# A change to a kernel

A Trainium2 kernel in raw Bass. Each change is traced through the code before it is run; then its result is given, and at the end why.

## The inputs

From the reference program:

~~~python
kernel_name = 'mk_decoder_postln_d2_seqx_r8_c4d401'
~~~

The reference program's inputs, by name, type and shape:

~~~text
x: float32 [16, 128, 128]
ctx_1024: float32 [16, 128, 128]
L0_attn_past_states: float32 [2, 1, 256, 128]
L0_attn_Wq: float32 [128, 128]
L0_attn_bq: float32 [128]
L0_attn_Wk: float32 [128, 128]
L0_attn_bk: float32 [128]
L0_attn_Wv: float32 [128, 128]
L0_attn_bv: float32 [128]
L0_attn_Wo: float32 [128, 128]
L0_attn_bo: float32 [128]
L0_attn_Wrq: float32 [128, 128]
L0_attn_brq: float32 [128]
L0_attn_Wrk: float32 [128, 128]
L0_attn_brk: float32 [128]
L0_attn_Wrv: float32 [128, 128]
L0_attn_brv: float32 [128]
L0_attn_Wg: float32 [256, 128]
L0_attn_bg: float32 [128]
L0_xattn_Wq: float32 [128, 128]
L0_xattn_bq: float32 [128]
L0_xattn_Wk: float32 [128, 128]
L0_xattn_bk: float32 [128]
L0_xattn_Wv: float32 [128, 128]
L0_xattn_bv: float32 [128]
L0_xattn_Wo: float32 [128, 128]
L0_xattn_bo: float32 [128]
L0_ffn_centroids: float32 [16, 128]
L0_ffn_expert_biases: float32 [16]
L0_ffn_Wr: float32 [16, 128, 128]
L0_ffn_br: float32 [16, 128]
L0_ffn_Ws: float32 [2, 128, 128]
L0_ffn_bs: float32 [2, 128]
L1_attn_g: float32 [1]
L1_attn_uv_w: float32 [640, 128]
L1_attn_gamma: float32 [2, 128]
L1_attn_beta: float32 [2, 128]
L1_attn_w_rel: float32 [255]
L1_attn_o_w: float32 [128, 256]
L1_attn_res_scale: float32 [128]
L1_xattn_Wq: float32 [128, 128]
L1_xattn_Wk: float32 [128, 128]
L1_xattn_Wv: float32 [128, 128]
L1_ffn_Wg: float32 [8, 128]
L1_ffn_ln_scale: float32 [8, 128]
L1_ffn_ln_bias: float32 [8, 128]
L1_ffn_W1: float32 [8, 128, 32]
L1_ffn_b1: float32 [8, 32]
L1_ffn_W2: float32 [8, 32, 128]
L1_ffn_b2: float32 [8, 128]
~~~

## The kernel

This version passes the check below. Parts that the changes do not touch are left out, as marked.

~~~python
from contextlib import ExitStack
import numpy as np
import concourse.bass as bass
from concourse import mybir
F32 = mybir.dt.float32
BF16 = mybir.dt.bfloat16
ALU = mybir.AluOpType
ACT = mybir.ActivationFunctionType
AX_X = mybir.AxisListType.X
P = 128
B = 16
NH, HD = 16, 8
# ... lines 13 to 19 left out
NE = 16
# ... lines 21 to 25 left out
def has(i, back):
    return not isinstance(i, int) or i >= back
def cap(v, most=B):
    return min(v, most) if isinstance(v, int) else v
def pipelined(eng, stages, count=B):
    deepest = max(lag for lag, _ in stages)
    peel = deepest + 2 + deepest % 2
    def step(n, parity):
        for lag, stage in stages:
            i = n - lag
            if not isinstance(i, int) or 0 <= i < count:
                stage(i, (parity - lag) % 2)
    for n in range(min(peel, count)):
        step(n, n)
    if peel < count:
        with eng.Fori(peel // 2, count // 2) as half:
            step(half * 2, 0)
            step(half * 2 + 1, 1)
    for n in range(count, count + deepest):
        step(n, n)
# ... lines 46 to 65 left out
    def after(self, name, count):
        return self[name], self.counted[name] + count
class Chip:
    pass
def declare(nc, ctx):
# ... lines 71 to 149 left out
    c.rest = sb("rest", [P, 2, 2 * P])
# ... lines 151 to 201 left out
    c.probs1_T = late([P, 2, P])
    c.small = late([P, 2, 4])
    c.choice = late([P, 3 * 8])
    c.mask = sb("mask", [P, 2, P], BF16)
    c.mask_T = late([P, 2, P], BF16)
    c.hid = late([P, 2, 2, P])
    c.masked = late([P, 2, 2, P])
    c.banks = ctx.enter_context(nc.psum_tensor("banks", [P, 8, 512], F32))
    c.misc = c.banks[:, 0, :]
    c.ctx_bank = c.banks[:, 1, :]
    c.max_banks = [c.banks[:, 2, :], c.banks[:, 3, :]]
    c.score_banks = [c.banks[:, 4, :], c.banks[:, 5, :]]
    c.score_pairs = [c.banks[:, 4:6, :].rearrange("p a b -> p (a b)"), c.banks[:, 6:8, :].rearrange("p a b -> p (a b)")]
    c.turn_bank = c.banks[:, 6, :]
    c.proj_bank = c.banks[:, 7, :]
    c.sem = s = Signals(lambda name: ctx.enter_context(nc.semaphore(name)))
    s.own("load_", "past self rest")
    s.own("set_", "memset bias")
    s.own("past_", "proj k v hi rest mid lo turned kt")
    s.own("self_", "x0 x1")
    s.own("cross_", "x0 x1")
    s.own("one_", "kv0 kv1")
    s.own("rq_", "hi rest mid lo turned qt")
    s.own("rec_", "maxprod max negmax max_turned max_rows score exp pv ctx o_turned recip norm ctx_sum "
                  "ctx_turned ctx_t out_pair gate_prod tanh gate diff mixed mix out_turned y stats")
    s.own("prep_", "a b c d")
    s.own("tables_", "gau")
    s.own("store_", "norm out")
    s.share([
        ("self_", "proj qk v hi rest mid lo q_turned k_turned qt kt maxprod*4 max*4 max_turned max_rows score*4 exp*4 "
                  "pv*4 ctx o_turned recip norm ctx_turned ctx_t out out_T keep rq_proj rq"),
        ("cross_", "proj qk v hi rest mid lo q_turned k_turned qt kt maxprod*4 max*4 max_turned max_rows score*4 "
                   "exp*4 pv*4 ctx o_turned recip norm ctx_turned ctx_t out out_T keep x_norm x_turned x_t stats"),
        ("moe_", "x_norm keep x_turned x_t logits_prod logits gate=%d shifted=1 exp=1 gates_turned=2 gates_t=2 "
                 "gate_rows*4 scaled*4 prod*4 out_t=4 out_turned=4 out=4 stats=4" % GATE_STEPS),
        ("gau_", "x_norm keep x_turned x_t proj base silu turn turn2 half rope qk biased kernel av h out_prod "
                 "out stats"),
        ("one_", "x_norm keep x_turned x_t proj qkv score max bias probs recip turned probs_t pv out stats"),
        ("top_", "x_norm keep x_turned x_t logits_prod logits choice*4 mask turned mask_t rows hidden gelu masked "
                 "out_prod out stats"),
    ])
    s.share([("ln%d_" % n, "var=7 std=1 rstd=1 scale2=1 aux=7 aux_std=1" if n == 3 else
              "var=7 std=1 rstd=1 scale2=1 aux=6 aux_std=1" if n == 5 else
              "var=7 std=1 rstd=1 scale2=0 aux=0 aux_std=0") for n in range(1, 7)])
    return c
Q_HI, Q_MID, Q_LO = slice(2, 5), slice(1, 6, 4), slice(0, 1)
K_HI, K_MID, K_LO = slice(0, 3), slice(3, 6, 2), slice(4, 5)
def slots(parts, which):
    return parts.rearrange("p j (s w) -> p j s w", s=SLOTS)[:, :, which, :]
def spread(x, n):
    return x.rearrange("p (j w) -> p j w", j=NJ).unsqueeze(2).broadcast_to([P, NJ, n, 2 * HD])
def pairs(x):
    return x.rearrange("p (j w) -> p j w", j=NJ)
def one_slot(parts, which):
    return parts.rearrange("p j (s w) -> p j s w", s=SLOTS)[:, :, which, :]
def lags(ph):
    return (1, 2, 3, 4) if ph == "cross_" else (0, 1, 2, 3)
def attention_pe(c, pe, ph):
    nc, s = c.nc, c.sem
    cross = ph == "cross_"
    A, Bs, C, D = lags(ph)
    misc_read = "out" if cross else "rq"
    def project(i, u):
        pe.wait_ge(*s.after(ph + "x%d" % u, (i - u) * 8 + 16))
        if cross:
            pe.wait_ge(*s.after(ph + "x_t", i + 1))
            nc.tensor.matmul(c.proj_bank[:, P:3 * P], c.kv_T[:, u, :], c.w_xkv[:, :], start=True, stop=True)
            nc.tensor.matmul(c.proj_bank[:, 0:P], c.x_T[:, u, :], c.w_xq[:, :],
                             start=True, stop=True).then_inc(s[ph + "proj"], 1)
            return
        if has(i, 1):
            pe.wait_ge(*s.after(ph + "v", i))
        nc.tensor.matmul(c.proj_bank[:, 0:3 * P], c.x_T[:, u, :], c.w_qkv[:, :],
                         start=True, stop=True).then_inc(s[ph + "proj"], 1)
    def turn_x(i, u):
        pe.wait_ge(*s.after(ph + "x_norm", i + 1))
        if has(i, 1):
            pe.wait_ge(*s.after(ph + "v", i))
        nc.tensor.transpose(c.proj_bank[:, 3 * P:4 * P], c.x_n[:, u, :], c.ident_f[:, :]).then_inc(s[ph + "x_turned"], 1)
    def turn_q(i, u):
# ... lines 282 to 289 stand in the diff
        last.then_inc(s[ph + "q_turned"], 1)
    def turn_k(i, u):
        pe.wait_ge(*s.after(ph + "qt", i + 1))
        for j in range(NJ):
            last = nc.tensor.transpose(c.turn_bank.bitcast(BF16)[0:ROWS, j * P:(j + 1) * P],
                                       c.parts[:, u, 1, j, :], c.ident_b[:, :])
        last.then_inc(s[ph + "k_turned"], 1)
    def max_scores(k):
        def stage(i, u):
            if k == 0:
                pe.wait_ge(*s.after(ph + "qt", i + 1))
                pe.wait_ge(*s.after(ph + "kt", i + 1))
            if k >= 2 or has(i, 1):
                pe.wait_ge(*s.after(ph + "max", i * 4 + (k - 1)))
            for j in (2 * k, 2 * k + 1):
                last = nc.tensor.matmul(c.max_banks[k % 2][:, (j % 2) * PAIR:(j % 2 + 1) * PAIR],
                                        c.QT[0:ROWS, u, j, :], c.KT[0:ROWS, u, 2 * j:2 * j + 2, :],
                                        start=True, stop=True)
            last.then_inc(s[ph + "maxprod"], 1)
        return stage
    def turn_max(i, u):
        pe.wait_ge(*s.after(ph + "max", i * 4 + 4))
        if has(i, 2):
            pe.wait_ge(*s.after(ph + misc_read, i - 1))
        nc.tensor.transpose(c.misc.bitcast(BF16)[ROWS:P, 0:P], c.negmax[:, u, :], c.ident_b[:, :])\
            .then_inc(s[ph + "max_turned"], 1)
    def scores(k):
        def stage(i, u):
            if k == 0:
                pe.wait_ge(*s.after(ph + "max_rows", i + 1))
            if k >= 2 or has(i, 1):
                pe.wait_ge(*s.after(ph + "exp", i * 4 + (k - 1)))
            for q in range(4):
                h = 4 * k + q
                last = nc.tensor.matmul(c.score_banks[k % 2][:, q * P:(q + 1) * P], c.KT[:, u, h, :],
                                        c.QT[:, u, h // 2, :], start=True, stop=True)
            last.then_inc(s[ph + "score"], 1)
        return stage
    def values(k):
        def stage(i, u):
            pe.wait_ge(*s.after(ph + "exp", i * 4 + k + 1))
            if k == 0 and has(i, 1):
                pe.wait_ge(*s.after(ph + "ctx", i))
            for q in range(4):
                last = nc.tensor.matmul(c.ctx_bank[HV * q:HV * (q + 1), k * P:(k + 1) * P],
                                        c.V[:, u, 4 * k + q, :], c.probs[:, k, q * P:(q + 1) * P],
                                        start=True, stop=True)
            last.then_inc(s[ph + "pv"], 1)
        return stage
    def turn_ctx(i, u):
        pe.wait_ge(*s.after(ph + "ctx", i + 1))
        pe.wait_ge(*s.after(ph + "max_rows", cap(i + 2)))
        if has(i, 1):
            pe.wait_ge(*s.after(ph + misc_read, i))
        for g in range(4):
            last = nc.tensor.transpose(c.misc[:, g * P:(g + 1) * P], c.o_T[:, u, g * P:(g + 1) * P],
                                       c.ident_f[:, :])
        last.then_inc(s[ph + "o_turned"], 1)
    def turn_norm(i, u):
        pe.wait_ge(*s.after(ph + "norm", i + 1))
        nc.tensor.transpose(c.misc[:, 0:P], c.ctx[:, u, :], c.ident_f[:, :]).then_inc(s[ph + "ctx_turned"], 1)
    def project_out(i, u):
        pe.wait_ge(*s.after(ph + "ctx_t", i + 1))
        if cross:
            nc.tensor.matmul(c.misc[:, 0:P], c.ctx_T[:, u, :], c.w_xo[:, :],
                             start=True, stop=True).then_inc(s[ph + "out_T"], 1)
            return
        nc.tensor.matmul(c.misc[:, 0:P], c.w_o[:, :], c.ctx_T[:, u, :],
                         start=True, stop=True).then_inc(s[ph + "out_T"], 1)
    def project_rq(i, u):
        pe.wait_ge(*s.after(ph + "out", i + 1))
        nc.tensor.matmul(c.misc[:, 0:P], c.out_Ts[:, u, :], c.w_rq[:, :],
# ... lines 362 to 376 stand in the diff
    A, Bs, C, D = lags(ph)
    def high(i, u):
        act.wait_ge(*s.after(ph + "qk", i + 1))
        if has(i, 2):
            act.wait_ge(*s.after(ph + "k_turned", i - 1))
        nc.scalar.copy(slots(c.parts[:, u, 0], Q_HI), spread(c.qk[:, u, 0:P], 3))
        nc.scalar.copy(slots(c.parts[:, u, 1], K_HI), spread(c.qk[:, u, P:2 * P], 3)).then_inc(s[ph + "hi"], 1)
    def middle(i, u):
        act.wait_ge(*s.after(ph + "rest", i + 1))
        nc.scalar.copy(slots(c.parts[:, u, 0], Q_MID), spread(c.rest[:, u, 0:P], 2))
        nc.scalar.copy(slots(c.parts[:, u, 1], K_MID), spread(c.rest[:, u, P:2 * P], 2)).then_inc(s[ph + "mid"], 1)
    def exp(k):
        def stage(i, u):
            act.wait_ge(*s.after(ph + "score", i * 4 + k + 1))
            if has(i, 1):
                act.wait_ge(*s.after(ph + "pv", i * 4 + (k - 3)))
            nc.scalar.activation(c.probs[:, k, 0:4 * P], c.score_banks[k % 2], ACT.Exp,
                                 scale=HEAD_SCALE).then_inc(s[ph + "exp"], 1)
        return stage
    def copy_q(i, u):
        act.wait_ge(*s.after(ph + "q_turned", i + 1))
        if has(i, 2):
            act.wait_ge(*s.after(ph + "score", i * 4 - 4))
        nc.scalar.copy(c.QT[0:ROWS, u], c.turn_bank.bitcast(BF16)[0:ROWS, :]
                       .rearrange("p (j t) -> p j t", j=NJ)).then_inc(s[ph + "qt"], 1)
    def copy_ctx(i, u):
        act.wait_ge(*s.after(ph + "pv", i * 4 + 4))
        if has(i, 2):
            act.wait_ge(*s.after(ph + "o_turned", i - 1))
        nc.scalar.copy(c.o_T[:, u, :], c.ctx_bank).then_inc(s[ph + "ctx"], 1)
    def copy_norm(i, u):
        act.wait_ge(*s.after(ph + "ctx_turned", i + 1))
        if has(i, 2):
            act.wait_ge(*s.after(ph + "out_T", i - 1))
        nc.scalar.copy(c.ctx_T[:, u, :], c.misc[:, 0:P]).then_inc(s[ph + "ctx_t"], 1)
    def copy_out(i, u):
        act.wait_ge(*s.after(ph + "out_T", i + 1))
        if has(i, 2):
            act.wait_ge(*s.after(ph + "rq_proj", i - 1))
            act.wait_ge(*s.after(ph + "keep", i - 1))
        nc.scalar.activation(c.out_Ts[:, u, :], c.misc[:, 0:P], ACT.Identity, bias=c.b_o[:, 0:1])\
            .then_inc(s[ph + "out"], 1)
    def copy_x(i, u):
        act.wait_ge(*s.after(ph + "x_turned", i + 1))
        if has(i, 2):
            act.wait_ge(*s.after(ph + "proj", i - 1))
        nc.scalar.copy(c.x_T[:, u, :], c.proj_bank[:, 3 * P:4 * P]).then_inc(s[ph + "x_t"], 1)
    def high_rq(i, u):
        act.wait_ge(*s.after("self_rq", i + 1))
        if has(i, 2):
            act.wait_ge(*s.after("rq_turned", i - 1))
        nc.scalar.copy(slots(c.rq_parts[:, u], Q_HI),
                       spread(c.rq[:, at(i), :].rearrange("p a d -> p (a d)"), 3)).then_inc(s["rq_hi"], 1)
    def middle_rq(i, u):
        act.wait_ge(*s.after("rq_rest", i + 1))
        nc.scalar.copy(slots(c.rq_parts[:, u], Q_MID), spread(c.rq_rest[:, u, :], 2)).then_inc(s["rq_mid"], 1)
    def copy_rq(i, u):
        act.wait_ge(*s.after("rq_turned", i + 1))
        nc.scalar.copy(c.rQT[0:ROWS, :, bass.ds(i * P, P)],
                       c.turn_bank.bitcast(BF16)[0:ROWS, :].rearrange("p (j t) -> p j t", j=NJ)).then_inc(s["rq_qt"], 1)
    if cross:
# ... lines 438 to 446 stand in the diff
    A, Bs, C, D = lags(ph)
    bias = c.b_xqkv if cross else c.b_qkv
    def add_bias(i, u):
        dve.wait_ge(*s.after(ph + "proj", i + 1))
        if has(i, 2):
            dve.wait_ge(*s.after(ph + "hi", i - 1))
        nc.vector.tensor_tensor(c.qk[:, u, :], c.proj_bank[:, 0:2 * P], bias[:, 0:2 * P], ALU.add)\
            .then_inc(s[ph + "qk"], 1)
    def add_v_bias(i, u):
        if has(i, 2):
            dve.wait_ge(*s.after(ph + "pv", i * 4 - 4))
        nc.vector.tensor_tensor(c.V[:, u, :, 0:HD], c.proj_bank[:, 2 * P:3 * P].rearrange("p (h d) -> p h d", h=NH),
                                bias[:, 2 * P:3 * P].rearrange("p (h d) -> p h d", h=NH), ALU.add)\
            .then_inc(s[ph + "v"], 1)
    def rest(i, u):
        dve.wait_ge(*s.after(ph + "hi", i + 1))
        if has(i, 2):
            dve.wait_ge(*s.after(ph + "mid", i - 1))
        both = c.parts[:, u].rearrange("p g j (s w) -> p (g j) s w", s=SLOTS)[:, :, 2, :]
        nc.vector.tensor_tensor(c.rest[:, u].rearrange("p (j w) -> p j w", w=2 * HD),
                                c.qk[:, u].rearrange("p (j w) -> p j w", w=2 * HD), both, ALU.subtract)\
            .then_inc(s[ph + "rest"], 1)
    def low(i, u):
        dve.wait_ge(*s.after(ph + "mid", i + 1))
        nc.vector.tensor_tensor(one_slot(c.parts[:, u, 0], 0), pairs(c.rest[:, u, 0:P]),
                                one_slot(c.parts[:, u, 0], 5), ALU.subtract)
        nc.vector.tensor_tensor(one_slot(c.parts[:, u, 1], 4), pairs(c.rest[:, u, P:2 * P]),
                                one_slot(c.parts[:, u, 1], 5), ALU.subtract).then_inc(s[ph + "lo"], 1)
    def copy_k(i, u):
        dve.wait_ge(*s.after(ph + "k_turned", i + 1))
        if has(i, 2):
            dve.wait_ge(*s.after(ph + "score", i * 4 - 4))
        src = c.turn_bank.bitcast(BF16)[0:ROWS, :].rearrange("p (j t) -> p j t", j=NJ)
        dst = c.KT[0:ROWS, u].rearrange("p (j two) t -> p two j t", two=2)
        nc.vector.tensor_scalar(dst[:, 0], src, c.head_mask[0:ROWS, 0:1], None, ALU.mult)
        nc.vector.tensor_scalar(dst[:, 1], src, c.head_mask[0:ROWS, 1:2], None, ALU.mult).then_inc(s[ph + "kt"], 1)
    def maximum(k):
        def stage(i, u):
            dve.wait_ge(*s.after(ph + "maxprod", i * 4 + k + 1))
            if k == 0 and has(i, 2):
                dve.wait_ge(*s.after(ph + "max_turned", i - 1))
            nc.vector.tensor_reduce(c.negmax[:, u, 4 * k:4 * k + 4],
                                    c.max_banks[k % 2].rearrange("p (h t) -> p h t", h=4), AX_X, ALU.max,
                                    negate=True).then_inc(s[ph + "max"], 1)
        return stage
    def max_rows(i, u):
        dve.wait_ge(*s.after(ph + "max_turned", i + 1))
        if has(i, 2):
            dve.wait_ge(*s.after(ph + "score", i * 4 - 4))
        nc.vector.tensor_copy(c.QT[ROWS:P, u], c.misc.bitcast(BF16)[ROWS:P, 0:P].unsqueeze(1)
                              .broadcast_to([P - ROWS, NJ, P])).then_inc(s[ph + "max_rows"], 1)
    def normalise(i, u):
        dve.wait_ge(*s.after(ph + "o_turned", i + 1))
        turned = c.misc.rearrange("p (h v) -> p h v", h=NH)
        nc.vector.reciprocal(c.recip[:, u, :], turned[:, :, HD]).then_inc(s[ph + "recip"], 1)
        dve.wait_ge(*s.after(ph + "recip", i + 1))
        if has(i, 2):
            dve.wait_ge(*s.after(ph + "ctx_turned", i - 1))
        nc.vector.scalar_tensor_tensor(c.ctx[:, u, :].rearrange("p (h d) -> p h d", h=NH), turned[:, :, 0:HD],
                                       2.0 if cross else 1.0,
                                       c.recip[:, u, :].unsqueeze(2).broadcast_to([P, NH, HD]), ALU.mult, ALU.mult)\
            .then_inc(s[ph + "norm"], 1)
    def add_rq_bias(i, u):
        dve.wait_ge(*s.after(ph + "rq_proj", i + 1))
        nc.vector.tensor_tensor(c.rq[:, at(i), :].rearrange("p a d -> p (a d)"), c.misc[:, 0:P], c.b_rq[:, :],
                                ALU.add).then_inc(s[ph + "rq"], 1)
    def norm_x(i, u):
        if has(i, 2):
            dve.wait_ge(*s.after(ph + "x_turned", i - 1))
            dve.wait_ge(*s.after(ph + "keep", i - 1))
        nc.vector.tensor_scalar(c.x_n[:, u, :], c.Y[:, at(i), :].rearrange("p a d -> p (a d)"),
                                c.mean[:, at(i)], c.rstd[:, at(i)], ALU.subtract, ALU.mult)\
            .then_inc(s[ph + "x_norm"], 1)
    def add_out(i, u):
        dve.wait_ge(*s.after(ph + "out_T", i + 1))
        dve.wait_ge(*s.after(ph + "keep", i + 1))
        y = c.Y[:, at(i), :].rearrange("p a d -> p (a d)")
        nc.vector.tensor_tensor(y, c.misc[:, 0:P], y, ALU.add).then_inc(s[ph + "out"], 1)
    def statistics(i, u):
        dve.wait_ge(*s.after(ph + "out", i + 1))
        nc.vector.bn_stats(c.ln_raw[:, at(i), :].rearrange("p a q -> p (a q)"),
                           c.Y[:, at(i), :].rearrange("p a d -> p (a d)")).then_inc(s[ph + "stats"], 1)
    def rest_rq(i, u):
        dve.wait_ge(*s.after("rq_hi", i + 1))
        if has(i, 2):
            dve.wait_ge(*s.after("rq_mid", i - 1))
        nc.vector.tensor_tensor(pairs(c.rq_rest[:, u, :]), c.rq[:, at(i), :].rearrange("p a (j w) -> p (a j) w", j=NJ),
                                one_slot(c.rq_parts[:, u], 2), ALU.subtract).then_inc(s["rq_rest"], 1)
    def low_rq(i, u):
        dve.wait_ge(*s.after("rq_mid", i + 1))
        nc.vector.tensor_tensor(one_slot(c.rq_parts[:, u], 0), pairs(c.rq_rest[:, u, :]),
                                one_slot(c.rq_parts[:, u], 5), ALU.subtract).then_inc(s["rq_lo"], 1)
    if cross:
        dve.wait_ge(*s.after("ln1_rstd", 1))
        pipelined(dve, [(C, max_rows), (A, add_bias), (Bs, copy_k), (D, normalise),
# ... lines 542 to 550 stand in the diff
        pool.wait_ge(*s.after(ph + "x_norm", i + 1))
        pool.tensor_tensor(c.Y[:, at(i), :].rearrange("p a d -> p (a d)"), c.x_n[:, u, :], c.b_xo[:, :], ALU.add)\
            .then_inc(s[ph + "keep"], 1)
    def keep(i, u):
        pool.wait_ge(*s.after(ph + "out", i + 1))
        pool.tensor_copy(c.out_T[:, bass.ds(i * P, P)], c.out_Ts[:, u, :]).then_inc(s[ph + "keep"], 1)
    pipelined(pool, [(0, residual) if ph == "cross_" else (3, keep)])
def attention_sp(c, sp, ph, x_T, dst, others=None):
    s = c.sem
    def load(i, u):
        if has(i, 2):
            sp.wait_ge(*s.after(ph + "proj", i - 1))
        sp.dma_start(dst[:, u, :], x_T[at(i)].rearrange("a p t -> p (a t)")).then_inc(s[ph + src + "%d" % u], 16)
        if others and isinstance(i, int) and i == 1:
            others()
    src = "kv" if ph == "one_" else "x"
    pipelined(sp, [(0, load)])
N_PAST = NP_PAST * S_PAST // P
def past_keys_pe(c, pe):
    nc, s = c.nc, c.sem
    def project(t, u):
        if t:
            pe.wait_ge(*s.after("past_v", t))
        nc.tensor.matmul(c.proj_bank[:, 0:2 * P], c.past_T[:, t * P:(t + 1) * P], c.w_rkv[:, :],
                         start=True, stop=True).then_inc(s["past_proj"], 1)
    def turn(t, u):
        pe.wait_ge(*s.after("past_lo", t + 1))
        if t:
            pe.wait_ge(*s.after("past_kt", t))
        for j in range(NJ):
            last = nc.tensor.transpose(c.turn_bank.bitcast(BF16)[0:ROWS, j * P:(j + 1) * P],
                                       c.parts[:, u, 1, j, :], c.ident_b[:, :])
        last.then_inc(s["past_turned"], 1)
    pe.wait_ge(*s.after("load_past", c.n_load_past * 16))
    pipelined(pe, [(0, project), (1, turn)], N_PAST)
def past_keys_act(c, act):
    nc, s = c.nc, c.sem
    def high(t, u):
        act.wait_ge(*s.after("past_k", t + 1))
        if t >= 2:
            act.wait_ge(*s.after("past_turned", t - 1))
        nc.scalar.copy(slots(c.parts[:, u, 1], K_HI), spread(c.qk[:, u, P:2 * P], 3)).then_inc(s["past_hi"], 1)
    def middle(t, u):
        act.wait_ge(*s.after("past_rest", t + 1))
        nc.scalar.copy(slots(c.parts[:, u, 1], K_MID), spread(c.rest[:, u, P:2 * P], 2)).then_inc(s["past_mid"], 1)
    pipelined(act, [(0, high), (0, middle)], N_PAST)
def past_keys_dve(c, dve):
    nc, s = c.nc, c.sem
    def add_bias(t, u):
        dve.wait_ge(*s.after("past_proj", t + 1))
        nc.vector.tensor_tensor(c.qk[:, u, P:2 * P], c.proj_bank[:, 0:P], c.b_rkv[:, 0:P], ALU.add)\
            .then_inc(s["past_k"], 1)
        nc.vector.scalar_tensor_tensor(c.rV[:, t, :, 0:HD], c.proj_bank[:, P:2 * P].rearrange("p (h d) -> p h d", h=NH),
                                       0.5, c.b_rv_half[:, :].rearrange("p (h d) -> p h d", h=NH),
                                       ALU.mult, ALU.add).then_inc(s["past_v"], 1)
    def rest(t, u):
        dve.wait_ge(*s.after("past_hi", t + 1))
        if t >= 2:
            dve.wait_ge(*s.after("past_mid", t - 1))
        nc.vector.tensor_tensor(pairs(c.rest[:, u, P:2 * P]), pairs(c.qk[:, u, P:2 * P]),
                                one_slot(c.parts[:, u, 1], 2), ALU.subtract).then_inc(s["past_rest"], 1)
    def low(t, u):
        dve.wait_ge(*s.after("past_mid", t + 1))
        nc.vector.tensor_tensor(one_slot(c.parts[:, u, 1], 4), pairs(c.rest[:, u, P:2 * P]),
                                one_slot(c.parts[:, u, 1], 5), ALU.subtract).then_inc(s["past_lo"], 1)
    def copy(t, u):
        dve.wait_ge(*s.after("past_turned", t + 1))
        src = c.turn_bank.bitcast(BF16)[0:ROWS, :].rearrange("p (j t) -> p j t", j=NJ)
        dst = c.rKT[0:ROWS, :, t * P:(t + 1) * P].rearrange("p (j two) t -> p two j t", two=2)
        nc.vector.tensor_scalar(dst[:, 0], src, c.head_mask[0:ROWS, 0:1], None, ALU.mult)
        nc.vector.tensor_scalar(dst[:, 1], src, c.head_mask[0:ROWS, 1:2], None, ALU.mult).then_inc(s["past_kt"], 1)
    dve.wait_ge(*s.after("load_past", c.n_load_past * 16))
    nc.vector.tensor_scalar(c.b_rv_half[:, :], c.b_rkv[:, P:2 * P], 0.5, None, ALU.mult)
    nc.vector.tensor_scalar(c.b_g_half[:, :], c.b_g[:, :], 0.5, None, ALU.mult).then_inc(s["set_bias"], 1)
    dve.wait_ge(*s.after("set_bias", 1))
    dve.wait_ge(*s.after("set_memset", 7))
    pipelined(dve, [(0, add_bias), (0, rest), (1, copy), (0, low)], N_PAST)
LEAD = 4
def over_pairs(eng, body):
    body(0)
# ... lines 631 to 638 left out
def past_attention_pe(c, pe):
    nc, s = c.nc, c.sem
    def max_scores(m, h):
        for v in range(2):
            if has_pair(m, -1) or h > 0:
                pe.wait_ge(*s.after("rec_max", m * 32 + (2 * h - 1 + v)))
            nc.tensor.matmul(c.max_banks[v], c.rQT[0:ROWS, h // 2, bass.ds(m * PAIR + v * P, P)],
                             c.rKT[0:ROWS, h, :], start=True, stop=True).then_inc(s["rec_maxprod"], 1)
# ... lines 647 to 652 left out
    def scores(n, k):
        g, t = k // 4, k % 4
        if k == 0:
            pe.wait_ge(*s.after("rec_max_rows", n + 1))
        if k >= 2 or has_pair(n, -1):
            pe.wait_ge(*s.after("rec_exp", n * 16 + (k - 1)))
        for q in range(4):
            h = 4 * g + q
            last = nc.tensor.matmul(c.score_pairs[k % 2][:, q * PAIR:(q + 1) * PAIR],
                                    c.rKT[:, h, t * P:(t + 1) * P], c.rQT[:, h // 2, bass.ds(n * PAIR, PAIR)],
                                    start=True, stop=True)
        last.then_inc(s["rec_score"], 1)
    def values(n, k):
        g, t = k // 4, k % 4
        past, half = t // 2, t % 2
        pe.wait_ge(*s.after("rec_exp", n * 16 + (k + 1)))
        if t == 0 and (g > 0 or has_pair(n, -1)):
            pe.wait_ge(*s.after("rec_ctx", n * 4 + g))
        for q in range(4):
            last = nc.tensor.matmul(c.ctx_bank[HV * q:HV * (q + 1), past * PAIR:(past + 1) * PAIR],
                                    c.rV[:, t, 4 * g + q, :], c.probs[:, k % 4, q * PAIR:(q + 1) * PAIR],
                                    start=(half == 0), stop=(half == 1))
        last.then_inc(s["rec_pv"], 1)
# ... lines 676 to 699 left out
    def body(n):
        for k in range(16):
            scores(n, k)
            if k > 0:
                values(n, k - 1)
            elif has_pair(n, -1):
                values(n - 1, 15)
            h, ahead = max_step(k)
            if has_pair(n, ahead):
                max_scores(n + ahead, h)
# ... lines 710 to 743 left out
    pe.wait_ge(*s.after("rq_qt", B))
    pe.wait_ge(*s.after("past_kt", N_PAST))
    for h in range(NH):
        max_scores(0, h)
    for h in range(LEAD):
        max_scores(1, h)
# ... lines 750 to 752 left out
    values(n, 15)
# ... lines 754 to 759 left out
def past_attention_act(c, act):
    nc, s = c.nc, c.sem
    def exp(n, k):
        act.wait_ge(*s.after("rec_score", n * 16 + (k + 1)))
        if k >= 4 or has_pair(n, -1):
            act.wait_ge(*s.after("rec_pv", n * 16 + (k - 3)))
        nc.scalar.activation(c.probs[:, k % 4, :], c.score_pairs[k % 2], ACT.Exp, scale=HEAD_SCALE)\
            .then_inc(s["rec_exp"], 1)
    def copy_ctx(n, g):
# ... lines 769 to 772 left out
    def max_rows(m):
# ... lines 774 to 792 left out
    def body(n):
        for k in range(16):
            exp(n, k)
            if k == 0 and has_pair(n, -1):
                copy_ctx(n - 1, 3)
            if k in (4, 8, 12):
                copy_ctx(n, k // 4 - 1)
# ... lines 800 to 803 left out
            if k == 13 and has_pair(n, 1):
                max_rows(n + 1)
    max_rows(0)
    over_pairs(act, body)
    n = NPAIR - 1
    copy_ctx(n, 3)
    copy_sum(n)
    tanh(n)
def past_attention_dve(c, dve):
    nc, s = c.nc, c.sem
    def maximum(m, h):
        if h == 0 and has_pair(m, -1):
            dve.wait_ge(*s.after("rec_negmax", m))
        for v in range(2):
            dve.wait_ge(*s.after("rec_maxprod", m * 32 + (2 * h + v + 1)))
            out = c.negmax[:, v, h:h + NH + 1:NH]
            nc.vector.tensor_reduce(out, c.max_banks[v].rearrange("p (a t) -> p a t", a=NP_PAST), AX_X, ALU.max,
                                    negate=True).then_inc(s["rec_max"], 1)
# ... lines 822 to 826 left out
    def normalise(n, g):
# ... lines 828 to 847 left out
    def body(n):
        for k in range(16):
            h, ahead = max_step(k)
            if has_pair(n, ahead):
                if h == 0:
                    hand_over(n + ahead - 1)
                maximum(n + ahead, h)
# ... lines 855 to 857 left out
            if k == 2 and before:
                normalise(n - 1, 3)
            if k in (6, 10, 14):
                normalise(n, k // 4 - 1)
# ... lines 862 to 865 left out
    for h in range(NH):
        maximum(0, h)
    hand_over(0)
    for h in range(LEAD):
        maximum(1, h)
    over_pairs(dve, body)
    n = NPAIR - 1
    normalise(n, 3)
# ... lines 874 to 956 left out
def route_pe(c, pe):
# ... lines 958 to 964 left out
    pipelined(pe, [(0, front_pe(c, pe, "moe_", False)), (1, logits)])
# ... lines 966 to 971 left out
def route_act(c, act):
# ... lines 973 to 976 left out
    pipelined(act, [(0, keep_x), (0, front_act(c, act, "moe_", "logits_prod"))])
    act.wait_ge(*s.after("moe_shifted", 1))
    nc.scalar.activation(c.route[:, 1], c.route[:, 0], ACT.Exp).then_inc(s["moe_exp"], 1)
def route_dve(c, dve):
    nc, s = c.nc, c.sem
    def add_bias(i, u):
# ... lines 983 to 986 left out
    pipelined(dve, [(0, front_dve(c, dve, "moe_", False)), (1, add_bias)])
# ... lines 988 to 1016 left out
    high, middle, low = (c.gate_parts[:, :, n * NE:(n + 1) * NE] for n in range(3))
    step(nc.vector.tensor_copy(high, c.route[:, 4]))
    step(nc.vector.tensor_tensor(c.route[:, 5], c.route[:, 4], high, ALU.subtract))
    step(nc.vector.tensor_copy(middle, c.route[:, 5]))
    step(nc.vector.tensor_tensor(low, c.route[:, 5], middle, ALU.subtract))
# ... lines 1022 to 1026 left out
def route_pool(c, pool):
# ... lines 1028 to 1032 left out
    pipelined(pool, [(0, keep)])
# ... lines 1034 to 1099 left out
def gau_pe(c, pe):
# ... lines 1101 to 1133 left out
    pipelined(pe, [(3, average), (4, output), (2, product), (1, project), (0, front_pe(c, pe, "gau_", True))])
def gau_act(c, act):
# ... lines 1136 to 1147 left out
    pipelined(act, [(1, silu), (0, front_act(c, act, "gau_", "proj"))])
def gau_dve(c, dve):
# ... lines 1150 to 1190 left out
    pipelined(dve, [(0, front_dve(c, dve, "gau_", True)), (3, gate), (4, add_out), (2, kernel_matrix),
                    (4, statistics_stage(c, dve, "gau_")), (1, turn)])
def gau_pool(c, pool):
# ... lines 1194 to 1204 left out
    pipelined(pool, [(1, turn2), (0, keep)])
# ... lines 1206 to 1225 left out
def one_head_pe(c, pe):
# ... lines 1227 to 1236 left out
    def scores(i, u):
        pe.wait_ge(*s.after("one_qkv", i + 1))
        if has(i, 1):
            pe.wait_ge(*s.after("one_probs", i))
        nc.tensor.matmul(c.banks[:, 5, 0:P], c.qkv1[:, u, 0:P], c.qkv1[:, u, P:2 * P], start=True, stop=True)\
            .then_inc(s["one_score"], 1)
# ... lines 1243 to 1247 left out
    def values(i, u):
        pe.wait_ge(*s.after("one_probs_t", i + 1))
        if has(i, 1):
            pe.wait_ge(*s.after("one_out", i))
        nc.tensor.matmul(c.banks[:, 3, 0:P], c.probs1_T[:, u, :], c.qkv1[:, u, 2 * P:3 * P], start=True, stop=True)\
            .then_inc(s["one_pv"], 1)
    pipelined(pe, [(3, turn_probs), (2, scores), (1, project), (3, values), (0, front_pe(c, pe, "one_", False))])
def one_head_act(c, act):
# ... lines 1256 to 1261 left out
    def exp(i, u):
        act.wait_ge(*s.after("one_bias", i + 1))
        if has(i, 2):
            act.wait_ge(*s.after("one_turned", i - 1))
            act.wait_ge(*s.after("one_recip", i - 1))
        nc.scalar.activation(c.probs1[:, u, :], c.banks[:, 5, 0:P], ACT.Exp, bias=c.small[:, u, 1:2], scale=ONE_SCALE,
                             accum_out=c.small[:, u, 2:3]).then_inc(s["one_probs"], 1)
    pipelined(act, [(2, exp), (1, copy_qkv), (0, front_act(c, act, "one_", "proj"))])
def one_head_dve(c, dve):
    nc, s = c.nc, c.sem
    def maximum(i, u):
        dve.wait_ge(*s.after("one_score", i + 1))
        if has(i, 2):
            dve.wait_ge(*s.after("one_bias", i - 1))
        nc.vector.tensor_reduce(c.small[:, u, 0:1], c.banks[:, 5, 0:P], AX_X, ALU.max, negate=True)\
            .then_inc(s["one_max"], 1)
        dve.wait_ge(*s.after("one_max", i + 1))
        if has(i, 2):
            dve.wait_ge(*s.after("one_probs", i - 1))
        nc.vector.tensor_scalar(c.small[:, u, 1:2], c.small[:, u, 0:1], ONE_SCALE, None, ALU.mult)\
            .then_inc(s["one_bias"], 1)
# ... lines 1283 to 1298 left out
    pipelined(dve, [(0, front_dve(c, dve, "one_", False)), (3, copy_probs), (2, maximum), (3, add_out),
                    (3, statistics_stage(c, dve, "one_"))])
def keep_pool(c, pool, ph):
# ... lines 1302 to 1305 left out
    pipelined(pool, [(0, keep)])
NX, HX = 8, 32
def top1_pe(c, pe):
# ... lines 1309 to 1344 left out
    pipelined(pe, [(2, turn_mask), (1, hidden), (3, output), (2, mask_rows), (0, front_pe(c, pe, "top_", True))])
def top1_act(c, act):
# ... lines 1347 to 1355 left out
    pipelined(act, [(1, gelu), (0, front_act(c, act, "top_", "hidden"))])
def top1_dve(c, dve):
# ... lines 1358 to 1398 left out
    pipelined(dve, [(0, front_dve(c, dve, "top_", True)), (2, copy_mask), (1, choose), (2, mask_hidden),
# ... lines 1400 to 1492 left out
def program(nc, a, out):
    with ExitStack() as ctx:
# ... lines 1495 to 1511 left out
        def _(sp):
# ... lines 1513 to 1515 left out
            def rest():
# ... lines 1517 to 1519 left out
            attention_sp(c, sp, "self_", a["x_T"], c.x_T, rest)
# ... lines 1521 to 1703 left out
~~~

## The check

Each version is built for the chip and then run in the instruction-level simulator with its race detector on. The run must end, and the outputs must be finite and agree with the reference within bounds. A version can fail by a data race, a semaphore race, a deadlock, NaN or inf, wrong values, a read of memory that it has not written, or a refusal by the build. The simulator fills memory that was never written with NaN and refuses most reads of bytes that still belong to an earlier tile.

## Change 1, to the kernel above

~~~diff
--- before.py
+++ after.py
@@ -282,8 +282,8 @@
         pe.wait_ge(*s.after(ph + "lo", i + 1))
         if has(i, 1):
             pe.wait_ge(*s.after(ph + "kt", i))
-        if not cross and has(i, 4):
-            pe.wait_ge(*s.after("rq_qt", i - 3))
+        if not cross and has(i, 5):
+            pe.wait_ge(*s.after("rq_qt", i - 4))
         for j in range(NJ):
             last = nc.tensor.transpose(c.turn_bank.bitcast(BF16)[0:ROWS, j * P:(j + 1) * P],
                                        c.parts[:, u, 0, j, :], c.ident_b[:, :])
@@ -362,15 +362,18 @@
                          start=True, stop=True).then_inc(s[ph + "rq_proj"], 1)
     def turn_rq(i, u):
         pe.wait_ge(*s.after("rq_lo", i + 1))
-        pe.wait_ge(*s.after("self_kt", cap(i + 4)))
+        pe.wait_ge(*s.after("self_kt", cap(i + 5)))
+        if has(i, 1):
+            pe.wait_ge(*s.after("rq_qt", i))
         for j in range(NJ):
             last = nc.tensor.transpose(c.turn_bank.bitcast(BF16)[0:ROWS, j * P:(j + 1) * P],
                                        c.rq_parts[:, u, j, :], c.ident_b[:, :])
         last.then_inc(s["rq_turned"], 1)
     pipelined(pe, [(Bs, turn_q), (C, turn_max)] + ([(A, turn_x)] if cross else []) + [(A, project), (Bs, turn_k), (D, turn_ctx), (C, scores(0)), (C, scores(1)),
-               (D, turn_norm), (Bs, max_scores(0)), (Bs, max_scores(1)), (C, values(0)), (C, scores(2)),
+               (D, turn_norm), (Bs, max_scores(0)), (Bs, max_scores(1))] + ([] if cross else [(D + 2, turn_rq)]) +
+              [(C, values(0)), (C, scores(2)),
                (D, project_out), (C, values(1)), (C, scores(3)), (Bs, max_scores(2)), (C, values(2)),
-               (Bs, max_scores(3))] + ([] if cross else [(D, project_rq), (D + 1, turn_rq)]) + [(C, values(3))])
+               (Bs, max_scores(3))] + ([] if cross else [(D, project_rq)]) + [(C, values(3))])
 def attention_act(c, act, ph):
     nc, s = c.nc, c.sem
     cross = ph == "cross_"
@@ -438,9 +441,9 @@
         pipelined(act, [(A, copy_x), (Bs, copy_q), (A, high), (C, exp(0)), (C, exp(1)), (D, copy_norm), (A, middle),
                         (C, exp(2)), (C, exp(3)), (C, copy_ctx)])
         return
-    pipelined(act, [(D + 1, high_rq), (Bs, copy_q), (A, high), (D + 1, middle_rq), (C, exp(0)), (C, exp(1)),
-                    (D, copy_norm), (A, middle), (C, exp(2)), (D, copy_out), (C, exp(3)), (C, copy_ctx),
-                    (D + 1, copy_rq)])
+    pipelined(act, [(D + 1, high_rq), (Bs, copy_q), (A, high), (C, exp(0)), (C, exp(1)),
+                    (D, copy_norm), (A, middle), (C, exp(2)), (D, copy_out), (D + 1, middle_rq), (C, exp(3)),
+                    (D + 2, copy_rq), (C, copy_ctx)])
 def attention_dve(c, dve, ph):
     nc, s = c.nc, c.sem
     cross = ph == "cross_"
@@ -542,9 +545,9 @@
                         (A, rest), (Bs, maximum(0)), (Bs, maximum(1)), (A, low), (D, add_out),
                         (Bs, maximum(2)), (0, norm_x), (Bs, maximum(3)), (A, add_v_bias), (D, statistics)])
         return
-    pipelined(dve, [(C, max_rows), (D + 1, rest_rq), (A, add_bias), (Bs, copy_k), (D, normalise),
-                    (A, rest), (Bs, maximum(0)), (D + 1, low_rq), (Bs, maximum(1)), (A, low), (Bs, maximum(2)), (Bs, maximum(3)),
-                    (D, add_rq_bias), (A, add_v_bias)])
+    pipelined(dve, [(C, max_rows), (A, add_bias), (D + 1, rest_rq), (Bs, copy_k), (D, normalise),
+                    (A, rest), (Bs, maximum(0)), (Bs, maximum(1)), (A, low), (Bs, maximum(2)),
+                    (Bs, maximum(3)), (D, add_rq_bias), (A, add_v_bias), (D + 1, low_rq)])
 def attention_pool(c, pool, ph):
     s = c.sem
     def residual(i, u):
~~~

### Trace

1. The hunks in order.
 - `turn_q`: the self-phase wait on `rq_qt` changes from `i - 3` for i >= 4 to `i - 4` for i >= 5. It touches `turn_bank`, bank 6.
 - `turn_rq`: `self_kt` goes from `cap(i + 4)` to `cap(i + 5)`, and a wait `rq_qt >= i` is added for i >= 1.
 - PE list: `turn_rq` moves from lag 4, late in the step, to lag 5 after `max_scores(1)`. `project_rq` keeps lag 3.
 - ACT list: `middle_rq` stays at lag 4 but moves after `copy_out`. `copy_rq` goes to lag 5, before `copy_ctx`.
 - DVE list: `rest_rq` moves after `add_bias`, and `low_rq` goes to the end of the step. Both keep lag 4.

2. Loop shape. PE and ACT now have deepest = 5, so `peel = 5 + 2 + 1 = 8`. Steps 0 to 7 are unrolled, `Fori(4, 8)` covers n = 8 to 15, and the tail runs n = 16 to 20. DVE keeps deepest 4, peel 6 and a tail to 19.
 In the loop, the lag-5 index runs from 3 to 10, so `cap(i + 5)`, uncapped when symbolic, gives 8 to 15, never above 16. Symbolic `has` returns true. The tightest use is `has(i, 2)` at lag 4 on DVE with i >= 2; `has(i, 5)` has i = n - 1 >= 7. The wait value `i - 4` starts at 3, and the `rQT` offset `i * P` runs from 384 to 1280. Parity `(parity - 5) % 2` matches i % 2. No index goes out of range.

3. Bank 6, first trips. Can `turn_q` overwrite an rq transpose that is still being read?
 At n = 5, PE runs turn_q(4), turn_k(4), turn_rq(0). No rq transpose precedes turn_q(4), so `has(4, 5)` being false loses nothing. turn_rq(0) waits `self_kt >= 5`, which is copy_k(4), the reader of turn_k(4).
 At n = 6, turn_q(5) waits `self_kt >= 5` and `rq_qt >= 1`, so copy_rq(0) has finished reading. turn_k(5) waits `qt >= 6`. turn_rq(1) waits `self_kt >= 6` and `rq_qt >= 1`. Each writer waits for the reader of the preceding contents.

4. Bank 6, middle and last trips.
 At n = 10: turn_q(9) waits kt >= 9 and rq_qt >= 5, where the last rq transpose was turn_rq(4), count 5. turn_k(9) waits qt >= 10. turn_rq(5) waits kt >= 10.
 At n = 16: turn_q(15) waits rq_qt >= 11, which is turn_rq(10) read. turn_rq(11) waits kt >= 16.
 At n = 17 to 20 there is no turn_q or turn_k, and kt is capped at 16, which has already been met. Does turn_rq(12) overwrite turn_rq(11) before it is read? The added `rq_qt >= 12` closes this: it counts copy_rq(11). The last trip, turn_rq(15), waits rq_qt >= 15. The Trainium skill's PSUM page says two engines on one bank and quadrant collide even on reads. Here copy_q, copy_k and copy_rq are separated by turns that wait for the preceding copy's semaphore, so no two readers overlap either.

5. `rq_parts[:, u]`, two slots, now with a longer life. high_rq(i) runs at step i + 4 and reuses the slot of i - 2. It waits `rq_turned >= i - 1`, which is turn_rq(i-2) complete, issued by PE at step i + 3. For i = 6: ACT step 10 waits for 5, given by turn_rq(4) at PE step 9. middle_rq(6) follows high_rq(6) through `rq_hi`, rest_rq and `rq_rest >= 7`. low_rq(6) waits `rq_mid >= 7`. All three writers are ordered after the read of the old slot. turn_rq(6) at step 11 waits `rq_lo >= 7`, so all slots are written: 2:5 by high, 1 and 5 by middle, 0 by low. Two slots still suffice.

6. `rq_rest[:, u]`. rest_rq(6) waits `rq_mid >= 5`, so middle_rq(4) has read the slot. Did low_rq(4), now last in DVE step 8, finish before rest_rq(6) in step 10 overwrites it? The vector page warns that queue order alone does not make a read-after-write safe; this is write-after-read. It is also ordered by semaphores: rest_rq(6) waits rq_hi(6), which waited rq_turned >= 5, and turn_rq(4) waited `rq_lo >= 5`. The read-after-write of `rq_rest` by low_rq(i) is carried by rq_rest to ACT to rq_mid. The read of `c.rq` by rest_rq is carried by self_rq to rq_hi.

7. Deadlock, steady step n, following the moved entries.
 - ACT begins with high_rq(n-4), needing self_rq >= n-3 from DVE step n-1 and rq_turned >= n-5 from PE step n-1.
 - DVE rest_rq(n-4), after add_bias(n), needs that high_rq and middle_rq(n-6) from ACT step n-2. It precedes copy_k(n-1), whose k_turned needs qt from copy_q(n-1), just after high_rq on ACT. There is no cycle.
 - PE turn_rq(n-5) needs rq_lo >= n-4, the last DVE item of step n-1, and kt >= n, which `max_scores(0)` on PE has already required in this step.
 - DVE low_rq(n-5) at step n-1 needs ACT middle_rq(n-5) at step n-1. That sits behind copy_out(n-4), which needs PE project_out(n-4) at step n-1. PE reaches it after turn_rq(n-6), which needs only step n-2 of low_rq and kt of step n-1.

8. Could low_rq at the end of DVE starve its own step? Within DVE step n, low_rq(n-4) waits for middle_rq(n-4), behind exp(2) and copy_out(n-3). copy_out waits out_T >= n-2, from project_out after values(0), scores(2) and ctx_t. ctx_t comes from copy_norm after normalise(n-3), early in the DVE step. All precede low_rq.
 ACT exp(3) is behind middle_rq(n-4), which needs rest_rq(n-4), early on DVE. PE values(3) needs exp(3), and add_v_bias(n) needs only pv >= 4n-4, the four values of n-2. copy_rq(n-5) waits turn_rq(n-5), in the middle of PE's step n. copy_ctx(n-2) behind it waits pv 4(n-1), the end of PE's step. turn_ctx(n-2) in the following step needs that copy. No wait points forward.

9. Project and misc. `project_rq` still waits `out >= i + 1` before overwriting `misc`. turn_max(n-2) waits `rq >= n-3`, given by add_rq_bias(n-4) in DVE step n-1. turn_ctx(n-3) waits `rq >= n-3` and max_rows >= n-1. Removing turn_rq from behind project_rq removes no wait that these used, since each carries its own.

10. Drain. low_rq(15) is in DVE step 19. turn_rq(15) and copy_rq(15) are in step 20. The past attention waits `rq_qt, B` = 16, and there are still exactly 16 increments. It gates the later use of banks 6 and 7 by `score_pairs`. The phase order in `program` is left out. If past_keys came later, its bank-6 turn(0) would wait `past_lo`, which depends on ACT's past high(0), queued after copy_rq(15); the Trainium skill describes ACT as strict FIFO.

11. Weighing. The changed counts match the new lag of 5, the one place where kt no longer orders successive rq transposes has its own wait, and no cycle appears. No operand changes shape or engine. The riskiest access is turn_rq(12) to turn_rq(15) writing bank 6 in the tail; `pe.wait_ge(*s.after("rq_qt", i))` closes it. The forecast is a pass.

Verdict before the run: it passes the check (chance of passing: 93 in 100).

### Result

The version passed the check.

## Why change 1 passed

A near version failed with a data race:

~~~text
PsumBankConflict: PSUM bank conflict (core 0): PE WRITE(banks) and the earlier Activation READ(banks) both use PSUM bank 6, partitions 0-31, and nothing orders them: the earlier instruction is Activation instruction #244 and engine PE is only synchronized with Activation instructions through #243.
Prior Instruction I-4895 : ACT TensorCopy wait:S[rq_turned]>=14 out=[dt.bfloat16@shared_set+1664:[[24576, 96], [2048, 8], [1, 128]]] in=[dt.bfloat16@banks_set+6144:[[8192, 96], [1, 1024]]]  update:S[rq_qt]++1
[cut]
~~~

From that version to this one:

~~~diff
--- before.py
+++ after.py
@@ -364,4 +364,6 @@
         pe.wait_ge(*s.after("rq_lo", i + 1))
         pe.wait_ge(*s.after("self_kt", cap(i + 5)))
+        if has(i, 1):
+            pe.wait_ge(*s.after("rq_qt", i))
         for j in range(NJ):
             last = nc.tensor.transpose(c.turn_bank.bitcast(BF16)[0:ROWS, j * P:(j + 1) * P],
~~~

Bank 6 (`turn_bank`) is most exposed in the drain, where `turn_rq` runs with no `turn_q` or `turn_k` between its trips. `cap(i + 5)` stays at 16 from i = 11, so `self_kt` orders nothing new. `pe.wait_ge(*s.after("rq_qt", i))` makes each transpose wait for the preceding `copy_rq`.

The near version lacks that line. Its message names an ACT read waiting `rq_turned` >= 14, which is `copy_rq`(13). The PE writer is likely `turn_rq`(14), in step 19. Its `rq_lo` >= 15 leads back to `middle_rq`(14), which the ACT list places just before `copy_rq`(13) in step 18. That fits "only synchronized with Activation instructions through #243", with #244 the copy.

Trips 12 and 13 had other cover. `turn_ctx`(14) and `turn_ctx`(15) precede them on PE and wait for `copy_ctx`, queued on ACT after `copy_rq`(11) and `copy_rq`(12). From step 19 no `turn_ctx` remains; trip 15 would be exposed as 14 is (not run).

The deciding rule, that a PSUM bank and quadrant must not be used by two engines unordered, is in both the message and the PSUM page.

On a chip. No chip run of this version is shown, and a pass in the simulator leaves that open.

The trace in hindsight. The forecast was right. Step 4 decided it, with "The added `rq_qt >= 12` closes this", and step 11 names the same line. One step is incomplete: step 7 says that `turn_rq`(n-6) "needs only" `low_rq` and kt, but it also waits `rq_qt` >= n-6, from `copy_rq`(n-7) in ACT step n-2. That wait points backwards, so the finding of no cycle stands. Step 4 asks about trip 12, which `copy_ctx` already orders through `turn_ctx`(14); the first trip that depends on the new line alone is 14, and no step noted this. Recounted and correct: peel 8, lag-5 index 3 to 10 in the loop, kt >= 16 at trip 11. The result settles, for the simulator, the deadlock doubts of steps 7 and 8 and the slot reuse of steps 5 and 6. Step 10's remark on `past_keys` rests on the left-out phase order.

To carry over. When a stage that reuses a PSUM bank gets a larger lag, trace the drain trip by trip: find where capped waits stop rising and neighbouring stages stop running, and check that a wait on the last reader of the bank remains.
